# A change to a kernel

A Trainium2 kernel in raw Bass. Each change is traced through the code before it is run; then its result is given, and at the end why.

## The inputs

The reference program's inputs, by name, type and shape:

~~~text
L0_attn_X: float32 [2, 1024, 512]
L0_attn_W_in: float32 [1536, 512]
L0_attn_b_in: float32 [1536]
L0_attn_W_out: float32 [512, 512]
L0_attn_b_out: float32 [512]
L0_ffn_gate_w: float32 [512, 1536]
L0_ffn_up_w: float32 [512, 1536]
L0_ffn_down_w: float32 [1536, 512]
L0_ffn_gate_scale: float32 [1536]
L0_ffn_up_scale: float32 [1536]
L0_ffn_down_scale: float32 [512]
~~~

## The kernel

This version passes the check below. Parts that the changes do not touch are left out, as marked.

~~~python
from contextlib import ExitStack
import numpy as np
import concourse.bass as bass
from concourse import mybir
P = 128
B, S, D, I = 2, 1024, 512, 1536
KC = D // P
IB = I // P
CH = 512
NCH = B * S // CH
TPC = CH // P
NT = B * S // P
TPB = S // P
ROT = D // 2
HALF = ROT // 2
IPP = KC
NPI = IB // IPP
F32 = mybir.dt.float32
F16 = mybir.dt.float16
BF16 = mybir.dt.bfloat16
U16 = mybir.dt.uint16
# ... lines 22 to 26 left out
RADD = bass.bass_isa.ReduceOp.add
LN_EPS = 1e-5
EXPONENT = 0x7F800000
EXPONENT_16 = 0x7F80
HALF_BIT_16 = 0x0040
MAGIC_UP = float(2 ** 20)
MAGIC_MIN = 1.5 * 2.0 ** 14
TINY = 2.0 ** -60
F16_MAX = 65504.0
PIECES = ([("k", 0), ("v", 0)] + [(w, n) for n in range(NPI) for w in "gu"]
# ... lines 37 to 46 stand in the diff
    return n, n + counts[step]
RING_A = ([("gate", 0, i) for i in range(IB)] + [("q", 0, m) for m in range(KC)] + [("asum", 0, 0)]
          + [("gate", 1, i) for i in range(IB)] + [("q", 1, m) for m in range(KC)])
KV_TILES = [[(w, c, t) for t in range(TPC) for w in "kv"] for c in range(2)]
UP_BLOCKS = [("up", 0, i) for i in range(IB)]
RING_B_REST = ([("down", 0, t) for t in range(TPC)] + [("out", 0, t) for t in range(TPC)]
               + [("up", 1, i) for i in range(IB)]
               + [("down", 1, t) for t in range(TPC)] + [("out", 1, t) for t in range(TPC)])
RING_B = [KV_TILES[0] + KV_TILES[1] + UP_BLOCKS + RING_B_REST,
# ... lines 56 to 58 left out
NA, NB = 2, 4
# ... lines 60 to 63 left out
def quant_at(key, k):
    return QUANT.index(key) * KC + k
def build(nc, x, w_in_t, b_qc, b_k, b_v, w_out_t, b_out, gate_w, up_w, down_w, gate_s, up_s, down_s,
          cos_f, sin_f, cos_t, sin_t, out):
    with ExitStack() as ctx:
        def sb(name, shape, dt=F32):
            return ctx.enter_context(nc.sbuf_tensor(name, shape, dt))
# ... lines 71 to 74 left out
        wg = sb("wg", [P, KC, I], F16)
        wu = sb("wu", [P, KC, I], F16)
        wd = sb("wd", [P, IB, D], BF16)
        wi_hi = sb("wi_hi", [P, KC, 3 * D], F16)
        wi_lo = sb("wi_lo", [P, KC, 3 * D], F16)
        wo_hi = sb("wo_hi", [P, KC, D], F16)
        wo_lo = sb("wo_lo", [P, KC, D], F16)
        raw = sb("raw", [P, NRAW, KC, D])
        gg = raw[:, 2, :, :]
        xt_hi = sb("xt_hi", [P, 2, KC, CH], F16)
# ... lines 85 to 91 stand in the diff
        veps = sb("veps", [P, NT])
        rstd = sb("rstd", [P, NT])
        shift = sb("shift", [P, NT])
        cosf = sb("cosf", [P, S])
        sinf = sb("sinf", [P, S])
        cost = sb("cost", [P, TPB, HALF])
        sint = sb("sint", [P, TPB, HALF])
        bk_row = sb("bk_row", [P, D])
# ... lines 100 to 110 stand in the diff
        ksin = sb("ksin", [P, 2, HALF])
        ksq = sb("ksq", [P, NT])
        krn = sb("krn", [P, NT])
        kv_sum = sb("kv_sum", [P, D])
        fu_hi = sb("fu_hi", [P, IB, CH], F16)
        fu_lo = sb("fu_lo", [P, IB, CH], F16)
        gate_work = sb("gate_work", [P, 4, CH])
        silu_g = gate_work[:, 0:2, :]
        fuse = gate_work[:, 2:4, :]
        qtmp = gate_work[:, 0:3, :]
        yy = sb("yy", [P, 3, D])
        magic = yy.rearrange("p a e -> p (a e)").bitcast(BF16).rearrange("p (a e) -> p a e", e=D)
        xf = sb("xf", [P, 2, D])
        xb = sb("xb", [P, 2, D])
        msum = xb
        ident = sb("ident", [P, P], F16)
        ones = sb("ones", [P, 1])
        mhalf = sb("mhalf", [P, 2])
        gs = sb("gs", [P, IB])
        ngs = sb("ngs", [P, IB])
        us = sb("us", [P, IB])
        nus = sb("nus", [P, IB])
# ... lines 133 to 141 left out
        inv = sb("inv", [P, 16])
# ... lines 143 to 146 left out
        ring_b = [psum(f"ring_b{n}", [P, 512]) for n in range(NB)]
        turn = [psum(f"turn{n}", [P, 2, KC, P], F16) for n in range(2)]
        x_landed = [sem(f"x_landed{n}") for n in range(4)]
# ... lines 150 to 161 left out
        xn_ready = sem("xn_ready")
        xn_hi_ready = sem("xn_hi_ready")
        xn_lo_ready = sem("xn_lo_ready")
# ... lines 165 to 169 left out
        scaled_up = sem("scaled_up")
        rounded = sem("rounded")
# ... lines 172 to 174 left out
        squares_ready = sem("squares_ready")
# ... lines 176 to 180 left out
        scale_ready = sem("scale_ready")
# ... lines 182 to 186 left out
        kv_added = sem("kv_added")
# ... lines 188 to 200 left out
        y_ready = sem("y_ready")
        yg_ready = sem("yg_ready")
        out_ready = sem("out_ready")
        dve_done = sem("dve_done")
        pool_done = sem("pool_done")
        NORMS = [("k", [("k", 0)]), ("v", [("v", 0)])] + [(f"f{n}", [("g", n), ("u", n)]) for n in range(NPI)] \
            + [("q", [("q", 0)]), ("o", [("o", 0)])]
        ORD = {name: n for n, (name, _) in enumerate(NORMS)}
        MAXIMA = [("scales", 0, 3), ("a0", 3, 1), ("a1", 4, 1)]
# ... lines 210 to 216 stand in the diff
        def wait_raw(eng, key):
            eng.wait_ge(raw_landed[PIECE[key] % NRAW], 16 * (PIECE[key] // NRAW + 1))
        def raw_source(key):
            kind, n = key
            if kind in "qkv":
                c = "qkv".index(kind) * D
                return w_in_t[:, c:c + D].rearrange("(k p) e -> p k e", p=P)
            if kind == "o":
                return w_out_t.rearrange("(k p) e -> p k e", p=P)
# ... lines 226 to 229 left out
        def split_of(key):
            kind = key[0]
            if kind == "o":
                return wo_hi[:, :, :], wo_lo[:, :, :], 3
            c = "qkv".index(kind) * D
            return wi_hi[:, :, c:c + D], wi_lo[:, :, c:c + D], "kvq".index(kind)
        def wait_converted(eng, key):
            if key in QUANT:
                eng.wait_ge(rounded, quant_at(key, KC - 1) + 1)
            else:
                eng.wait_ge(w_lo_ready, KC * (split_of(key)[2] + 1))
        block = ctx.enter_context(nc.Block())
# ... lines 242 to 253 stand in the diff
                sp.dma_start(raw[:, n % NRAW, :, :], raw_source(PIECES[n])).then_inc(raw_landed[n % NRAW], 16)
            def load_xf(t):
                if t >= 2:
                    sp.wait_ge(out_ready, t - 1)
                sp.dma_start(xf[:, t % 2, :], x[t * P:(t + 1) * P, :]).then_inc(xf_landed[t % 2], 16)
            def store(t):
                sp.wait_ge(out_ready, t + 1)
                sp.dma_start(out[t * P:(t + 1) * P, :], yy[:, t % 3, :]).then_inc(out_stored[t % 3], 16)
# ... lines 262 to 266 left out
            for dst, src in ((gs, gate_s), (us, up_s), (bq, b_qc)):
                sp.dma_start(dst[:, :], src).then_inc(small_landed, 16)
            for row, src in ((bk_row, b_k), (bv_row, b_v), (ds_row, down_s), (bo_row, b_out)):
                sp.dma_start(row[:, :], src.rearrange("(a e) -> a e", a=1).broadcast_to([P, D]))\
# ... lines 271 to 273 left out
            sp.dma_start(cost[:, :, :], cos_t).then_inc(table_t_landed, 16)
            sp.dma_start(sint[:, :, :], sin_t).then_inc(table_t_landed, 16)
            for n in range(3, 9):
                load_piece(n)
            sp.dma_start(cosf[:, :], cos_f).then_inc(table_f_landed, 16)
            sp.dma_start(sinf[:, :], sin_f).then_inc(table_f_landed, 16)
# ... lines 280 to 283 left out
            for j in range(NCH):
                for t in range(j * TPC, (j + 1) * TPC):
# ... lines 286 to 288 left out
                    if t + 2 < NT:
                        load_xf(t + 2)
            for n in range(3):
                sp.wait_ge(out_stored[n], 16 * len(range(n, NT, 3)))
        @block.gpsimd
        def _(pool):
            own = [0]
            def done(ins):
                own[0] += 1
                ins.then_inc(pool_done, 1)
                return own[0]
# ... lines 300 to 302 left out
            pool.wait_ge(ident_zero, 1)
            pool.affine_select(out=ident[:, :], in_=ident[:, :], compare_op=ALU.not_equal, fill=1.0, base=0,
                               pattern=[[-1, P]], channel_multiplier=1).then_inc(ident_ready, 1)
            pool.wait_ge(consts_ready, 2)
            def rsqrt_var(t):
                pool.wait_ge(stats_ready, t + 1)
                n = done(pool.tensor_scalar(veps[:, t:t + 1], mv[:, t, 1:2], LN_EPS, 1.0, ALU.add, ALU.mult))
                pool.wait_ge(pool_done, n)
# ... lines 311 to 317 stand in the diff
                done(pool.tensor_scalar(shift[:, t:t + 1], mv[:, t, 0:1], rstd[:, t:t + 1], -1.0, ALU.mult, ALU.mult))
            def norm_step(j, step):
# ... lines 320 to 327 stand in the diff
                cols = slice(c, c + n)
                pool.wait_ge(ssqp_ready, ORD[name] + 1)
                m = done(pool.partition_all_reduce(norm2[:, cols], ssqp[:, cols], P, RADD))
                pool.wait_ge(pool_done, m)
                more = (1.25, 3.0) if n == 2 else (1.0, TINY)
                m = done(pool.tensor_scalar(norm2[:, cols], norm2[:, cols], more[0], more[1], ALU.mult, ALU.add))
                pool.wait_ge(pool_done, m)
                pool.tensor_tensor(rnorm[:, cols], norm2[:, cols], mhalf[:, 0:n], ALU.pow).then_inc(rnorm_ready, 1)
            def maximum(name):
                c, n = COL[name], MAXIMA[MORD[name]][2]
                pool.wait_ge(part_max, MORD[name] + 1)
                pool.partition_all_reduce(mr[:, c:c + n], mx[:, c:c + n], P, RMAX).then_inc(all_max, 1)
            def rotate_k(t):
                if t == 0:
                    pool.wait_ge(table_t_landed, 32)
# ... lines 343 to 349 stand in the diff
                    n = done(pool.tensor_tensor(ksin[:, a, :], k[:, a, :], s, ALU.mult))
                norm_k(t)
                pool.wait_ge(pool_done, n)
                pool.tensor_tensor(k[:, 0, :], kcos[:, 0, :], ksin[:, 1, :], ALU.subtract).then_inc(k_rotated, 1)
                pool.tensor_tensor(k[:, 1, :], kcos[:, 1, :], ksin[:, 0, :], ALU.add).then_inc(k_rotated, 1)
            def norm_k(t):
                pool.wait_ge(ksq_ready, t + 1)
                n = done(pool.tensor_tensor(krn[:, t:t + 1], ksq[:, t:t + 1], mhalf[:, 0:1], ALU.pow))
                pool.wait_ge(pool_done, n)
                pool.tensor_scalar(krn[:, t:t + 1], krn[:, t:t + 1], 1e12, 0.0, ALU.min, ALU.max)\
                    .then_inc(krn_ready, 1)
            def add_kv(t):
                pool.wait_ge(kv_ready, t + 1)
# ... lines 363 to 372 stand in the diff
                    if t % TPC:
                        add_kv(t - 1)
                add_kv(t)
            def kv_first():
                rsqrt_var(TPC)
                for t in range(TPB):
                    rotate_k(t)
                    if t:
# ... lines 381 to 383 left out
                    if t < TPC:
                        shift_of(TPC + t)
                    if t == 1:
                        maximum("scales")
                    if t == TPB - 2:
                        norms("f0")
                add_kv(t)
            def rotate_q(j):
                if j == 0:
                    pool.wait_ge(table_f_landed, 32)
                pool.wait_ge(fu_lo_ready, IB * (j + 1))
                pool.wait_ge(fu_hi_ready, IB * (j + 1))
# ... lines 396 to 398 left out
                done(pool.tensor_tensor(qtmp[:, 0, :], q32[:, 0, :], c, ALU.mult))
                done(pool.tensor_tensor(qtmp[:, 1, :], q32[:, 1, :], s, ALU.mult))
                n = done(pool.tensor_tensor(qtmp[:, 2, :], q32[:, 0, :], s, ALU.mult))
                pool.wait_ge(pool_done, n)
                pool.tensor_tensor(q32[:, 0, :], qtmp[:, 0, :], qtmp[:, 1, :], ALU.subtract).then_inc(q_rotated, 1)
                pool.wait_ge(q_rotated, 2 * j + 1)
                n = done(pool.tensor_tensor(qtmp[:, 0, :], q32[:, 1, :], c, ALU.mult))
                pool.wait_ge(pool_done, n)
                pool.tensor_tensor(q32[:, 1, :], qtmp[:, 0, :], qtmp[:, 2, :], ALU.add).then_inc(q_rotated, 1)
            def residual(t):
# ... lines 409 to 411 left out
                pool.tensor_tensor(xb[:, t % 2, :], xb[:, t % 2, :], bo_row[:, :], ALU.add).then_inc(xb_ready, 1)
            def finish(t):
                pool.wait_ge(yg_ready, t + 1)
                pool.tensor_tensor(yy[:, t % 3, :], yy[:, t % 3, :], xf[:, t % 2, :], ALU.add).then_inc(out_ready, 1)
            def fuse_low(j, i):
                n = IB * j + i
                pool.wait_ge(fuse_ready, n + 1)
                pool.wait_ge(fu_hi_ready, n + 1)
                pool.tensor_tensor(fu_lo[:, i, :], fuse[:, n % 2, :], fu_hi[:, i, :], ALU.subtract)\
                    .then_inc(fu_lo_ready, 1)
            for step in range(TPC + 1):
                norm_step(0, step)
            norms("k")
            norms("v")
            for j in range(NCH):
# ... lines 427 to 430 left out
                for i in range(IB):
# ... lines 432 to 435 left out
                    if j == 0 and i in NORMS_AT:
                        norms(NORMS_AT[i])
                if j == 0:
                    fuse_low(j, IB - 1)
# ... lines 440 to 448 left out
                residual(first + 1)
                for t in range(first, first + TPC):
                    finish(t)
                    if t + 2 < first + TPC:
                        residual(t + 2)
        @block.scalar
        def _(act):
            def xn_high(t):
# ... lines 457 to 463 stand in the diff
                nc.scalar.activation(xt_hi[:, (t // TPC) % 2, :, c:c + P], turn[t % 2][:, 0, :, :], ACT.Copy)
                nc.scalar.activation(xt_lo[:, (t // TPC) % 2, :, c:c + P], turn[t % 2][:, 1, :, :], ACT.Copy)\
                    .then_inc(xt_ready, 1)
            def sum_squares(key):
                wait_raw(act, key)
                kind, n = key
                if kind in "gu":
                    dst = (wg if kind == "g" else wu)[:, :, n * D:(n + 1) * D]
                else:
                    dst = split_of(key)[0]
                for k in range(KC):
                    nc.scalar.activation(dst[:, k, :], raw_of(key)[:, k, :], ACT.Square,
                                         accum_out=ssq[:, PIECE[key], k:k + 1]).then_inc(squares_ready, 1)
            def scale_up(n0, n1):
                for n in range(n0, n1):
                    key, k = QUANT[n // KC], n % KC
                    if k == 0:
                        if key[0] in "gu":
                            sum_squares(key)
                        wait_raw(act, key)
                    if n >= NMAGIC:
# ... lines 485 to 495 stand in the diff
                act.wait_ge(rounded, KC * (QUANT.index(("d", n)) + 1))
                nc.scalar.activation(wd[:, n * KC:(n + 1) * KC, :], wd[:, n * KC:(n + 1) * KC, :], ACT.Copy,
                                     scale=inv[:, SC[f"f{n}"]:SC[f"f{n}"] + 1]).then_inc(wd_ready, 1)
            def square_k(t):
# ... lines 500 to 506 stand in the diff
                act.wait_ge(a_full, at_a("gate", j, i) + 1)
                if n >= 2:
                    act.wait_ge(fuse_ready, n - 1)
                nc.scalar.activation(silu_g[:, n % 2, :], ring_a[at_a("gate", j, i) % NA][:, :], ACT.Silu,
                                     scale=ngs[:, i:i + 1]).then_inc(silu_ready, 1)
            def fuse_high(j, i):
                n = IB * j + i
                act.wait_ge(fuse_ready, n + 1)
                nc.scalar.activation(fu_hi[:, i, :], fuse[:, n % 2, :], ACT.Copy).then_inc(fu_hi_ready, 1)
            def gate_up(j):
                for i in range(IB):
                    silu_gate(j, i)
                    if i:
                        fuse_high(j, i - 1)
# ... lines 521 to 532 stand in the diff
                        if 6 <= i < 6 + TPC:
                            evacuate_turned((j + 1) * TPC + i - 6)
                fuse_high(j, IB - 1)
            def shift_x(t):
                act.wait_ge(xf_landed[t % 2], 16 * (t // 2 + 1))
                if t >= 2:
                    act.wait_ge(y_ready, t - 1)
# ... lines 540 to 550 stand in the diff
                    act.wait_ge(a_full, a + 1)
                    nc.scalar.activation(q32[:, m, :], ring_a[a % NA][:, :], ACT.Identity, bias=bq[:, m:m + 1],
                                         scale=inv[:, SC["q"]:SC["q"] + 1]).then_inc(q_ready, 1)
            def y_high(j):
                act.wait_ge(asc_ready, j // 2 + 1)
                for m in (2, 3, 0, 1):
                    if m < 2:
                        act.wait_ge(q_rotated, 2 * j + m + 1)
                    else:
                        act.wait_ge(q_ready, KC * j + m + 1)
                    nc.scalar.activation(y_hi[:, m, :], q32[:, m, :], ACT.Copy, scale=asc[:, j // 2, m:m + 1])\
                        .then_inc(y_hi_ready, 1)
            def silu_down(j):
                for t in range(j * TPC, (j + 1) * TPC):
                    act.wait_ge(down_ready, t + 1)
                    nc.scalar.activation(gg[:, t % TPC, :], gg[:, t % TPC, :], ACT.Silu, scale=-1.0)\
# ... lines 567 to 582 stand in the diff
                    for t in range(TPB):
                        if TPC <= t + 1 < 2 * TPC:
                            evacuate_turned(t + 1)
                        square_k(t)
                        if t < TPC:
                            xn_high(TPC + t)
                        scale_up(*round_range(t + 1))
                elif j == 2:
                    for t in range(j * TPC, (j + 1) * TPC):
                        square_k(t)
                gate_up(j)
                if j == 2:
                    for t in range((j + 1) * TPC, (j + 2) * TPC):
                        square_k(t)
                take_q(j)
# ... lines 598 to 604 stand in the diff
                    nc.scalar.activation(asum[:, j // 2, :], ring_a[a % NA][:, 0:KC], ACT.Copy)\
                        .then_inc(asum_ready, 1)
                y_high(j)
                for t in range(2):
                    shift_x(j * TPC + t)
                silu_down(j)
                for t in range(2, TPC):
                    shift_x(j * TPC + t)
        @block.vector
        def _(dve):
            own = [0]
            def done(ins):
                own[0] += 1
                ins.then_inc(dve_done, 1)
                return own[0]
            def then(ins):
# ... lines 621 to 645 stand in the diff
                dve.wait_ge(squares_ready, KC * (SUMMED.index(pieces[-1]) + 1))
                dve.tensor_reduce(ssqp[:, c:c + n], ssq[:, c:c + n, :], AX_X, ALU.add).then_inc(ssqp_ready, 1)
            def power_of(ap):
                then(dve.tensor_scalar(ap.bitcast(U32), ap.bitcast(U32), EXPONENT, None, ALU.bitwise_and))
            def piece_scale(kind):
                c, r = SC[kind], rnorm[:, PIECE[(kind, 0)]:PIECE[(kind, 0)] + 1]
                dve.wait_ge(rnorm_ready, ORD[kind] + 1)
# ... lines 653 to 663 stand in the diff
            def small_maxima():
                for c, src in enumerate((gs, us, bq)):
                    ins = dve.tensor_reduce(mx[:, c:c + 1], src[:, :], AX_X, ALU.max, apply_absolute_value=True)
                    if c < 2:
                        done(ins)
                dve.wait_ge(dve_done, own[0])
                ins.then_inc(part_max, 1)
            def ffn_room():
                dve.wait_ge(all_max, MORD["scales"] + 1)
                then(dve.tensor_tensor(room[:, 0:1], mr[:, 0:1], mr[:, 1:2], ALU.mult))
                then(dve.tensor_scalar(room[:, 0:1], room[:, 0:1], TINY, D / (F16_MAX * 0.99), ALU.max, ALU.mult))
                then(dve.reciprocal(room[:, 1:2], room[:, 0:1]))
            def ffn_scale(n):
                c, r = SC[f"f{n}"], PIECE[("g", n)]
                dve.wait_ge(rnorm_ready, ORD[f"f{n}"] + 1)
                then(dve.scalar_tensor_tensor(scl[:, c:c + 1], rnorm[:, r:r + 1], room[:, 1:2], rnorm[:, r + 1:r + 2],
                                              ALU.mult, ALU.mult))
                power_of(scl[:, c:c + 1])
                then(dve.reciprocal(inv[:, c:c + 1], scl[:, c:c + 1]))
                dve.tensor_scalar(nus[:, n * IPP:(n + 1) * IPP], us[:, n * IPP:(n + 1) * IPP],
                                  scl[:, c:c + 1], -1.0, ALU.mult, ALU.mult).then_inc(scale_ready, 1)
            def quantised(key, k):
                kind, n = key
                if kind == "d":
# ... lines 688 to 711 stand in the diff
                        if n >= 2:
                            dve.wait_ge(rounded, n - 1)
# ... lines 714 to 726 stand in the diff
                n = at_b("v", j, t % TPC)
                dve.wait_ge(b_full, n + 1)
                if t:
                    dve.wait_ge(kv_ready, t)
                dve.scalar_tensor_tensor(vv[:, :], ring_b[n % NB][:, :], inv[:, SC["v"]:SC["v"] + 1],
                                         bv_row[:, :], ALU.mult, ALU.add).then_inc(v_ready, 1)
            def times_v(t):
# ... lines 734 to 740 stand in the diff
                    take_k(t)
                    if t % TPC:
                        times_v(t - 1)
                    take_v(t)
                times_v(t)
            def kv_first():
                for t in range(TPB):
                    take_k(t)
                    if t < TPC - 1:
# ... lines 750 to 752 left out
                    if 1 <= t < TPC + 1:
                        xn_low(TPC + t - 1)
                    quantise(*round_range(t))
                    if t == TPB - 3:
# ... lines 757 to 761 left out
            def fuse_block(j, i):
                n = IB * j + i
# ... lines 764 to 768 left out
                if j == 0 and i % IPP == 0:
                    dve.wait_ge(scale_ready, ORD[f"f{i // IPP}"] + 1)
                dve.scalar_tensor_tensor(fuse[:, n % 2, :], ring_b[b % NB][:, :], nus[:, i:i + 1],
                                         silu_g[:, n % 2, :], ALU.mult, ALU.mult).then_inc(fuse_ready, 1)
            def fuse_low(j, i):
                n = IB * j + i
                dve.wait_ge(fu_hi_ready, n + 1)
                dve.tensor_tensor(fu_lo[:, i, :], fuse[:, n % 2, :], fu_hi[:, i, :], ALU.subtract)\
                    .then_inc(fu_lo_ready, 1)
            def gate_up(j):
                for i in range(IB):
                    if j and i:
# ... lines 781 to 786 stand in the diff
                        if i == 3:
# ... lines 788 to 798 stand in the diff
                    fuse_low(j, IB - 1)
            def take_down(j):
                for t in range(TPC):
                    b = at_b("down", j, t)
                    dve.wait_ge(b_full, b + 1)
                    if j:
                        dve.wait_ge(out_ready, j * TPC - TPC + t + 1)
                    dve.tensor_tensor(gg[:, t, :], ring_b[b % NB][:, :], ds_row[:, :], ALU.mult)\
                        .then_inc(down_ready, 1)
            def scale_a(b):
                c, y = COL[f"a{b}"], SC[f"y{b}"]
# ... lines 810 to 813 left out
                then(dve.tensor_scalar(mr[:, c:c + 1], mr[:, c:c + 1], TINY, qmax[:, 1:2], ALU.max, ALU.mult))
                then(dve.reciprocal(scl[:, y:y + 1], mr[:, c:c + 1]))
# ... lines 816 to 818 left out
                then(dve.reciprocal(inv[:, y:y + 1], scl[:, y:y + 1]))
                then(dve.tensor_tensor(inv[:, y:y + 1], inv[:, y:y + 1], inv[:, SC["o"]:SC["o"] + 1], ALU.mult))
            def q_bound():
                c = SC["q"]
                dve.wait_ge(scale_ready, ORD["q"] + 1)
                then(dve.tensor_scalar(qmax[:, 0:1], inv[:, c:c + 1], 32.0, TINY, ALU.mult, ALU.add))
                then(dve.scalar_tensor_tensor(qmax[:, 1:2], mr[:, 2:3], 2.0 ** -14, qmax[:, 0:1],
                                              ALU.mult, ALU.add))
            def y_low(j):
                for n, m in enumerate((2, 3, 0, 1)):
                    dve.wait_ge(y_hi_ready, KC * j + n + 1)
                    dve.scalar_tensor_tensor(y_lo[:, m, :], q32[:, m, :], asc[:, j // 2, m:m + 1], y_hi[:, m, :],
                                             ALU.mult, ALU.subtract).then_inc(y_lo_ready, 1)
            def take_out(j):
                y = SC[f"y{j // 2}"]
                for t in range(j * TPC, (j + 1) * TPC):
                    b = at_b("out", j, t % TPC)
                    dve.wait_ge(b_full, b + 1)
                    dve.wait_ge(xb_ready, t + 1)
                    if t >= 3:
                        dve.wait_ge(out_stored[t % 3], 16 * (t // 3))
                    dve.scalar_tensor_tensor(yy[:, t % 3, :], ring_b[b % NB][:, :], inv[:, y:y + 1],
                                             xb[:, t % 2, :], ALU.mult, ALU.add).then_inc(y_ready, 1)
                    dve.wait_ge(y_ready, t + 1)
# ... lines 843 to 849 stand in the diff
            add_squares("v")
            weight_low(("k", 0))
            piece_scale("v")
            weight_low(("v", 0))
            dve.wait_ge(small_landed, 16 * 7)
            small_maxima()
            then(dve.tensor_scalar(ngs[:, :], gs[:, :], -1.0, None, ALU.mult))
            statistics(TPC)
            for j in range(NCH):
# ... lines 859 to 867 left out
                if j == 0:
                    quantise(round_range(TPB + IB - 1)[1], len(QUANT) * KC)
                    add_squares("o")
                    piece_scale("o")
                    weight_low(("o", 0))
# ... lines 873 to 878 left out
        def _(pe):
# ... lines 880 to 884 left out
            def wait_a_free(a):
# ... lines 886 to 888 left out
                if kind == "gate":
                    pe.wait_ge(silu_ready, IB * j + i + 1)
# ... lines 891 to 894 left out
            def wait_b_free(b):
# ... lines 896 to 898 left out
                if kind == "up":
                    pe.wait_ge(fuse_ready, IB * j + i + 1)
# ... lines 901 to 903 left out
            def fill_b(kind, j, n):
                b = at_b(kind, j, n)
                if b >= NB:
                    wait_b_free(b - NB)
                return ring_b[b % NB]
            def transposes(t):
                if t == 0:
                    pe.wait_ge(ident_ready, 1)
                pe.wait_ge(xn_lo_ready, t + 1)
                pe.wait_ge(xn_hi_ready, t + 1)
                if t >= 2:
                    pe.wait_ge(xt_ready, t - 1)
                for h in range(2):
                    for k in range(KC):
                        last = pe.transpose(turn[t % 2][:, h, k, :], xn_hl[:, t % 2, h, k * P:(k + 1) * P],
# ... lines 919 to 937 left out
            def gate_up(j):
                pe.wait_ge(xt_ready, TPC * (j + 1))
                for i in range(IB):
                    for kind, w, fill, full in (("g", wg, lambda: fill_a("gate", j, i), a_full),
                                                ("u", wu, lambda: fill_b("up", j, i), b_full)):
                        dst = fill()
                        if j == 0 and i % IPP == 0:
                            pe.wait_ge(rounded, quant_at((kind, i // IPP), KC - 1) + 1)
# ... lines 946 to 952 left out
            def down(j):
                pe.wait_ge(fu_lo_ready, IB * (j + 1))
                pe.wait_ge(fu_hi_ready, IB * (j + 1))
                cuts = [(0, IB)] if j else [(n * IPP, (n + 1) * IPP) for n in range(NPI)]
                for first, end in cuts:
                    if j == 0:
                        pe.wait_ge(wd_ready, end // IPP)
                    for t in range(TPC):
                        dst = fill_b("down", j, t)
                        c = t * P
                        for i in range(first, end):
                            pe.matmul(dst[:, :], fu_hi[:, i, c:c + P], wd[:, i, :], start=(i == 0), stop=False)
                            last = pe.matmul(dst[:, :], fu_lo[:, i, c:c + P], wd[:, i, :], start=False,
                                             stop=(i == IB - 1))
                        if end == IB:
                            last.then_inc(b_full, 1)
            def sum_tokens(b):
                dst = fill_a("asum", 2 * b, 0)
                pe.wait_ge(kv_added, TPB * (b + 1))
                pe.wait_ge(consts_ready, 2)
                for m in range(KC):
                    last = pe.matmul(dst[:, m:m + 1], kv_sum[:, m * P:(m + 1) * P], ones[:, :], start=True, stop=True)
# ... lines 975 to 1000 left out
            for j in range(NCH):
                if j == 0:
                    for t in range(TPB):
# ... lines 1004 to 1018 left out
def rotation_tables():
    inv_freq = (1.0 / (10000.0 ** (np.arange(0, ROT, 2, dtype=np.float64) / ROT))).astype(np.float32)
    angle = (np.arange(S, dtype=np.float32)[:, None] * inv_freq[None, :]).astype(np.float64)
    return np.cos(angle).astype(np.float32), np.sin(angle).astype(np.float32)
def kernel(L0_attn_X, L0_attn_W_in, L0_attn_b_in, L0_attn_W_out, L0_attn_b_out, L0_ffn_gate_w, L0_ffn_up_w,
# ... lines 1024 to 1027 left out
    order = np.concatenate([np.arange(0, ROT, 2), np.arange(1, ROT, 2), np.arange(ROT, D)])
# ... lines 1029 to 1031 left out
    arrays = {
# ... lines 1033 to 1042 left out
        "gate_s": c(np.asarray(L0_ffn_gate_scale).reshape(IB, P).T),
        "up_s": c(np.asarray(L0_ffn_up_scale).reshape(IB, P).T),
# ... lines 1045 to 1047 left out
        "cos_t": c(cos.reshape(TPB, P, HALF).transpose(1, 0, 2)),
        "sin_t": c(sin.reshape(TPB, P, HALF).transpose(1, 0, 2)),
# ... lines 1050 to 1056 left out
~~~

## The check

Each version is built for the chip and then run in the instruction-level simulator with its race detector on. The run must end, and the outputs must be finite and agree with the reference within bounds. A version can fail by a data race, a semaphore race, a deadlock, NaN or inf, wrong values, a read of memory that it has not written, or a refusal by the build. The simulator fills memory that was never written with NaN and refuses most reads of bytes that still belong to an earlier tile.

## Change 1, to the kernel above

~~~diff
--- before.py
+++ after.py
@@ -37,10 +37,11 @@
           + [("d", 0), ("q", 0), ("d", 1), ("d", 2), ("o", 0)])
 PIECE = {key: n for n, key in enumerate(PIECES)}
 QUANT = [key for key in PIECES if key[0] in "gud"]
+NK = 3
 NMAGIC = 6
 NRAW = 3
-ROUND_KV = [1, 1, 1, 1, 2, 2, 2, 2]
-ROUND_GU = [2, 2, 2, 2, 2, 1, 2, 1, 2, 2, 0, 0]
+ROUND_KV = [0, 2, 0, 2, 2, 2, 2, 2]
+ROUND_GU = [2, 2, 2, 2, 2, 2, 2, 0, 2, 2, 0, 0]
 def round_range(step):
     counts = ROUND_KV + ROUND_GU
     n = sum(counts[:step])
@@ -85,7 +86,6 @@
         xt_lo = sb("xt_lo", [P, 2, KC, CH], F16)
         x_in = sb("x_in", [P, TPC, D])
         q32 = x_in
-        xn = sb("xn", [P, 2, D])
         xn_hl = sb("xn_hl", [P, 2, 2, D], F16)
         bn6 = sb("bn6", [P, 2, 6])
         mv = sb("mv", [P, NT, 2])
@@ -100,11 +100,11 @@
         bv_row = sb("bv_row", [P, D])
         bo_row = sb("bo_row", [P, D])
         ds_row = sb("ds_row", [P, D])
-        kv_or_y = sb("kv_or_y", [P, 4, D])
-        kk = kv_or_y[:, 0:2, :]
-        vv = kv_or_y[:, 2, :]
-        square = kv_or_y[:, 3, :]
-        y_halves = kv_or_y[:, :, :].rearrange("p a e -> p (a e)").bitcast(F16)
+        kv_or_y = sb("kv_or_y", [P, NK + 2, D])
+        kk = kv_or_y[:, 0:NK, :]
+        vv = kv_or_y[:, NK, :]
+        square = kv_or_y[:, NK + 1, :]
+        y_halves = kv_or_y[:, 0:4, :].rearrange("p a e -> p (a e)").bitcast(F16)
         y_hi = y_halves[:, 0:KC * CH].rearrange("p (m t) -> p m t", m=KC)
         y_lo = y_halves[:, KC * CH:2 * KC * CH].rearrange("p (m t) -> p m t", m=KC)
         kcos = sb("kcos", [P, 2, HALF])
@@ -210,7 +210,8 @@
         COL = {name: first for name, first, _ in MAXIMA}
         MORD = {name: n for n, (name, _, _) in enumerate(MAXIMA)}
         SC = {"k": 0, "v": 1, "f0": 2, "f1": 3, "f2": 4, "q": 5, "o": 6, "y0": 7, "y1": 8}
-        NORMS_AT = {2: "f1", 6: "f2", 9: "q"}
+        LOW_BY_VECTOR = [t for t in range(2 * TPC) if t in (1, 3) or t >= TPC]
+        NORMS_AT = {2: "f1", 6: "f2", 8: "q"}
         SUMMED = [key for _, pieces in NORMS for key in pieces]
         def raw_of(key):
             return raw[:, PIECE[key] % NRAW, :, :]
@@ -242,12 +243,12 @@
         @block.sync
         def _(sp):
             def load_x(t):
-                if t >= 4:
-                    sp.wait_ge(xn_ready, t - 3)
+                if t >= TPC:
+                    sp.wait_ge(xn_lo_ready, t - TPC + 1)
                 if t >= 2 * TPC and t % TPC == 0:
                     sp.wait_ge(y_hi_ready, KC * (t // TPC - 1))
                     sp.wait_ge(y_lo_ready, KC * (t // TPC - 1))
-                sp.dma_start(x_in[:, t % 4, :], x[t * P:(t + 1) * P, :]).then_inc(x_landed[t % 4], 16)
+                sp.dma_start(x_in[:, t % TPC, :], x[t * P:(t + 1) * P, :]).then_inc(x_landed[t % 4], 16)
             def load_piece(n):
                 if n >= NRAW:
                     wait_converted(sp, PIECES[n - NRAW])
@@ -311,7 +312,7 @@
                 pool.tensor_tensor(rstd[:, t:t + 1], veps[:, t:t + 1], mhalf[:, 0:1], ALU.pow).then_inc(rstd_ready, 1)
             def xn_low(t):
                 pool.wait_ge(xn_hi_ready, t + 1)
-                pool.tensor_tensor(xn_hl[:, t % 2, 1, :], xn[:, t % 2, :], xn_hl[:, t % 2, 0, :], ALU.subtract)\
+                pool.tensor_tensor(xn_hl[:, t % 2, 1, :], x_in[:, t % TPC, :], xn_hl[:, t % 2, 0, :], ALU.subtract)\
                     .then_inc(xn_lo_ready, 1)
             def shift_of(t):
                 pool.wait_ge(rstd_ready, t + 1)
@@ -320,8 +321,10 @@
                 if step < TPC:
                     rsqrt_var(j * TPC + step)
                 if 1 <= step:
-                    xn_low(j * TPC + step - 1)
-                    shift_of(j * TPC + step - 1)
+                    t = j * TPC + step - 1
+                    if t not in LOW_BY_VECTOR:
+                        xn_low(t)
+                    shift_of(t)
             def norms(name):
                 pieces = NORMS[ORD[name]][1]
                 c, n = PIECE[pieces[0]], len(pieces)
@@ -343,7 +346,7 @@
                 else:
                     pool.wait_ge(k_rotated, 2 * t)
                 pool.wait_ge(k_ready, t + 1)
-                k = kk[:, t % 2, 0:ROT].rearrange("p (a f) -> p a f", a=2)
+                k = kk[:, t % NK, 0:ROT].rearrange("p (a f) -> p a f", a=2)
                 c, s = cost[:, t % TPB, :], sint[:, t % TPB, :]
                 for a in range(2):
                     done(pool.tensor_tensor(kcos[:, a, :], k[:, a, :], c, ALU.mult))
@@ -363,10 +366,10 @@
                 if t % TPB == 0:
                     if t:
                         pool.wait_ge(a_full, at_a("asum", 0, 0) + 1)
-                    pool.tensor_copy(kv_sum[:, :], kk[:, t % 2, :]).then_inc(kv_added, 1)
+                    pool.tensor_copy(kv_sum[:, :], kk[:, t % NK, :]).then_inc(kv_added, 1)
                 else:
                     pool.wait_ge(kv_added, t)
-                    pool.tensor_tensor(kv_sum[:, :], kv_sum[:, :], kk[:, t % 2, :], ALU.add).then_inc(kv_added, 1)
+                    pool.tensor_tensor(kv_sum[:, :], kv_sum[:, :], kk[:, t % NK, :], ALU.add).then_inc(kv_added, 1)
             def kv(j):
                 for t in range(j * TPC, (j + 1) * TPC):
                     rotate_k(t)
@@ -457,7 +460,7 @@
                 act.wait_ge(xn_ready, t + 1)
                 if t >= 2:
                     act.wait_ge(turned, t - 1)
-                nc.scalar.activation(xn_hl[:, t % 2, 0, :], xn[:, t % 2, :], ACT.Copy).then_inc(xn_hi_ready, 1)
+                nc.scalar.activation(xn_hl[:, t % 2, 0, :], x_in[:, t % TPC, :], ACT.Copy).then_inc(xn_hi_ready, 1)
             def evacuate_turned(t):
                 act.wait_ge(turned, t + 1)
                 c = (t % TPC) * P
@@ -485,11 +488,11 @@
                         act.wait_ge(rounded, n - NMAGIC + 1)
                     nc.scalar.activation(magic[:, n % NMAGIC, :], raw_of(key)[:, k, :], ACT.Copy, scale=MAGIC_UP)\
                         .then_inc(scaled_up, 1)
-            def weight_high(key, col):
+            def weight_high(key, k0=0, k1=KC):
                 hi, _, _ = split_of(key)
-                act.wait_ge(scale_ready, col + 1)
+                act.wait_ge(scale_ready, ORD[key[0]] + 1)
                 act.wait_ge(squares_ready, KC * (SUMMED.index(key) + 1))
-                for k in range(KC):
+                for k in range(k0, k1):
                     nc.scalar.activation(hi[:, k, :], raw_of(key)[:, k, :], ACT.Copy,
                                          scale=scl[:, SC[key[0]]:SC[key[0]] + 1]).then_inc(w_hi_ready, 1)
             def scale_down(n):
@@ -500,7 +503,7 @@
                 act.wait_ge(k_ready, t + 1)
                 if t:
                     act.wait_ge(ksq_ready, t)
-                nc.scalar.activation(square[:, :], kk[:, t % 2, :], ACT.Square, accum_out=ksq[:, t:t + 1])\
+                nc.scalar.activation(square[:, :], kk[:, t % NK, :], ACT.Square, accum_out=ksq[:, t:t + 1])\
                     .then_inc(ksq_ready, 1)
             def silu_gate(j, i):
                 n = IB * j + i
@@ -521,12 +524,12 @@
                     if j == 0:
                         if i + 1 < IB:
                             scale_up(*round_range(TPB + i + 1))
-                        if i == 7:
+                        if i == 6:
                             sum_squares(("q", 0))
-                        if i == 9:
+                        if i in (9, 10):
+                            weight_high(("q", 0), 2 * (i - 9), 2 * (i - 8))
+                        if i == IB - 1:
                             scale_down(0)
-                        if i == 10:
-                            weight_high(("q", 0), ORD["q"])
                     elif j + 1 < NCH:
                         if 2 <= i < 2 + TPC:
                             xn_high((j + 1) * TPC + i - 2)
@@ -540,11 +543,11 @@
                 nc.scalar.activation(xb[:, t % 2, :], xf[:, t % 2, :], ACT.Identity, bias=shift[:, t:t + 1],
                                      scale=rstd[:, t:t + 1]).then_inc(x_shifted, 1)
             def take_q(j):
-                act.wait_ge(xn_ready, min(TPC * (j + 2), NT))
+                act.wait_ge(xn_lo_ready, min(TPC * (j + 2), NT))
                 for m in range(KC):
-                    if j == 0:
-                        n = round_range(TPB + IB - 1)[1] + 2 * m
-                        scale_up(n, min(n + 2, len(QUANT) * KC))
+                    if j == 0 and m < 2:
+                        n = round_range(TPB + IB - 1)[1]
+                        scale_up(n + 4 * m, n + 4 if m == 0 else len(QUANT) * KC)
                         if m == 1:
                             scale_down(1)
                     a = at_a("q", j, m)
@@ -567,16 +570,16 @@
                         .then_inc(g_ready, 1)
             xn_high(0)
             xn_high(1)
+            sum_squares(("k", 0))
             evacuate_turned(0)
             xn_high(2)
-            sum_squares(("k", 0))
             evacuate_turned(1)
             xn_high(3)
             evacuate_turned(2)
+            weight_high(("k", 0))
+            evacuate_turned(3)
             sum_squares(("v", 0))
-            evacuate_turned(3)
-            weight_high(("k", 0), ORD["k"])
-            weight_high(("v", 0), ORD["v"])
+            weight_high(("v", 0))
             scale_up(*round_range(0))
             for j in range(NCH):
                 if j == 0:
@@ -598,7 +601,7 @@
                 if j == 0:
                     sum_squares(("o", 0))
                     scale_down(2)
-                    weight_high(("o", 0), ORD["o"])
+                    weight_high(("o", 0))
                 if j % 2 == 0:
                     a = at_a("asum", j, 0)
                     act.wait_ge(a_full, a + 1)
@@ -621,25 +624,26 @@
                 dve.wait_ge(dve_done, done(ins))
             def statistics(t):
                 dve.wait_ge(x_landed[t % 4], 16 * (t // 4 + 1))
-                then(dve.bn_stats(bn6[:, t % 2, :], x_in[:, t % 4, :]))
+                then(dve.bn_stats(bn6[:, t % 2, :], x_in[:, t % TPC, :]))
                 dve.bn_aggr(mv[:, t, :], bn6[:, t % 2, :]).then_inc(stats_ready, 1)
             def normalise(t):
                 dve.wait_ge(rstd_ready, t + 1)
                 dve.wait_ge(stats_ready, t + 1)
-                if t >= 2:
-                    dve.wait_ge(xn_lo_ready, t - 1)
-                dve.tensor_scalar(xn[:, t % 2, :], x_in[:, t % 4, :], mv[:, t, 0:1], rstd[:, t:t + 1],
+                dve.tensor_scalar(x_in[:, t % TPC, :], x_in[:, t % TPC, :], mv[:, t, 0:1], rstd[:, t:t + 1],
                                   ALU.subtract, ALU.mult).then_inc(xn_ready, 1)
             def xn_low(t):
                 dve.wait_ge(xn_hi_ready, t + 1)
                 dve.wait_ge(xn_ready, t + 1)
-                dve.tensor_tensor(xn_hl[:, t % 2, 1, :], xn[:, t % 2, :], xn_hl[:, t % 2, 0, :], ALU.subtract)\
+                dve.tensor_tensor(xn_hl[:, t % 2, 1, :], x_in[:, t % TPC, :], xn_hl[:, t % 2, 0, :], ALU.subtract)\
                     .then_inc(xn_lo_ready, 1)
             def norm_step(j, step):
                 if step < TPC:
                     statistics(j * TPC + step)
                 if 1 <= step < TPC + 1:
                     normalise(j * TPC + step - 1)
+                t = j * TPC + step - 2
+                if step >= 2 and t in LOW_BY_VECTOR:
+                    xn_low(t)
             def add_squares(name):
                 pieces = NORMS[ORD[name]][1]
                 c, n = PIECE[pieces[0]], len(pieces)
@@ -653,11 +657,11 @@
                 power_of(r)
                 then(dve.tensor_scalar(scl[:, c:c + 1], r, 2.0 ** 15, None, ALU.mult))
                 dve.reciprocal(inv[:, c:c + 1], scl[:, c:c + 1]).then_inc(scale_ready, 1)
-            def weight_low(key):
+            def weight_low(key, k0=0, k1=KC):
                 _, lo, n = split_of(key)
                 hi, _, _ = split_of(key)
                 dve.wait_ge(scale_ready, ORD[key[0]] + 1)
-                for k in range(KC):
+                for k in range(k0, k1):
                     dve.wait_ge(w_hi_ready, KC * n + k + 1)
                     dve.scalar_tensor_tensor(lo[:, k, :], raw_of(key)[:, k, :], scl[:, SC[key[0]]:SC[key[0]] + 1],
                                              hi[:, k, :], ALU.mult, ALU.subtract).then_inc(w_lo_ready, 1)
@@ -688,24 +692,15 @@
                     return wd[:, n * KC + k, :]
                 return (wg if kind == "g" else wu)[:, k, n * D:(n + 1) * D]
             def quantise(n0, n1):
-                summed = {}
-                made = {}
-                for step in range(n0, n1 + 2 if n1 > n0 else n0):
-                    if n0 <= step - 2:
-                        n = step - 2
-                        key = QUANT[n // KC]
-                        if key[0] in "gu":
-                            dve.wait_ge(squares_ready, KC * (SUMMED.index(key) + 1))
-                        dve.wait_ge(dve_done, summed[n])
-                        dve.scalar_tensor_tensor(quantised(key, n % KC), magic[:, n % NMAGIC, :], MAGIC_MIN,
-                                                 msum[:, n % 2, :], ALU.max, ALU.subtract).then_inc(rounded, 1)
-                    if step < n1:
-                        m = magic[:, step % NMAGIC, :].bitcast(U16)
-                        dve.wait_ge(scaled_up, step + 1)
-                        made[step] = done(dve.tensor_scalar(m, m, EXPONENT_16, HALF_BIT_16, ALU.bitwise_and,
-                                                            ALU.bitwise_or))
-                    if n0 <= step - 1 < n1:
-                        n = step - 1
+                for pair in range(n0, n1, 2):
+                    blocks = range(pair, min(pair + 2, n1))
+                    made, summed = {}, {}
+                    for n in blocks:
+                        m = magic[:, n % NMAGIC, :].bitcast(U16)
+                        dve.wait_ge(scaled_up, n + 1)
+                        made[n] = done(dve.tensor_scalar(m, m, EXPONENT_16, HALF_BIT_16, ALU.bitwise_and,
+                                                         ALU.bitwise_or))
+                    for n in blocks:
                         key = QUANT[n // KC]
                         wait_raw(dve, key)
                         dve.wait_ge(dve_done, made[n])
@@ -714,13 +709,20 @@
                         summed[n] = done(dve.scalar_tensor_tensor(
                             msum[:, n % 2, :], magic[:, n % NMAGIC, :], MAGIC_MIN, raw_of(key)[:, n % KC, :],
                             ALU.max, ALU.add))
+                    for n in blocks:
+                        key = QUANT[n // KC]
+                        if key[0] in "gu":
+                            dve.wait_ge(squares_ready, KC * (SUMMED.index(key) + 1))
+                        dve.wait_ge(dve_done, summed[n])
+                        dve.scalar_tensor_tensor(quantised(key, n % KC), magic[:, n % NMAGIC, :], MAGIC_MIN,
+                                                 msum[:, n % 2, :], ALU.max, ALU.subtract).then_inc(rounded, 1)
             def take_k(t):
                 j = t // TPC
                 n = at_b("k", j, t % TPC)
                 dve.wait_ge(b_full, n + 1)
-                if t >= 2:
-                    dve.wait_ge(kv_added, t - 1)
-                dve.scalar_tensor_tensor(kk[:, t % 2, :], ring_b[n % NB][:, :], inv[:, SC["k"]:SC["k"] + 1],
+                if t >= NK:
+                    dve.wait_ge(kv_added, t - NK + 1)
+                dve.scalar_tensor_tensor(kk[:, t % NK, :], ring_b[n % NB][:, :], inv[:, SC["k"]:SC["k"] + 1],
                                          bk_row[:, :], ALU.mult, ALU.add).then_inc(k_ready, 1)
             def take_v(t):
                 j = t // TPC
@@ -734,7 +736,7 @@
                 dve.wait_ge(krn_ready, t + 1)
                 dve.wait_ge(k_rotated, 2 * (t + 1))
                 dve.wait_ge(v_ready, t + 1)
-                dve.scalar_tensor_tensor(kk[:, t % 2, :], kk[:, t % 2, :], krn[:, t:t + 1], vv[:, :],
+                dve.scalar_tensor_tensor(kk[:, t % NK, :], kk[:, t % NK, :], krn[:, t:t + 1], vv[:, :],
                                          ALU.mult, ALU.mult).then_inc(kv_ready, 1)
             def kv(j):
                 for t in range(j * TPC, (j + 1) * TPC):
@@ -781,6 +783,9 @@
                         fuse_low(j, i - 1)
                     fuse_block(j, i)
                     if j == 0:
+                        if i == 9:
+                            piece_scale("q")
+                            q_bound()
                         quantise(*round_range(TPB + i))
                         if i + 1 in NORMS_AT:
                             add_squares(NORMS_AT[i + 1])
@@ -788,11 +793,8 @@
                             ffn_scale(1)
                         if i == 7:
                             ffn_scale(2)
-                        if i == 10:
-                            piece_scale("q")
-                            q_bound()
-                        if i == 11:
-                            weight_low(("q", 0))
+                        if i >= 10:
+                            weight_low(("q", 0), 2 * (i - 10), 2 * (i - 9))
                     elif j + 1 < NCH and i < TPC + 1:
                         norm_step(j + 1, i)
                 if j:
@@ -843,7 +845,7 @@
                     dve.wait_ge(g_ready, t + 1)
                     dve.tensor_tensor(yy[:, t % 3, :], yy[:, t % 3, :], gg[:, t % TPC, :], ALU.mult)\
                         .then_inc(yg_ready, 1)
-            for step in range(TPC + 1):
+            for step in range(TPC + 2):
                 norm_step(0, step)
             add_squares("k")
             piece_scale("k")
~~~

### Trace

1. The hunks in order.
- Constants: NK=3; ROUND_KV and ROUND_GU are reshaped.
- `xn` is removed; `x_in` (4 slots, alias `q32`) will hold the normalised rows.
- `kv_or_y` grows from 4 to 5 slots: kk 0..2, vv 3, square 4; `y_halves` covers 0..3.
- `LOW_BY_VECTOR` is added; "q" in NORMS_AT moves from 9 to 8.
- `load_x` waits on `xn_lo_ready` instead of `xn_ready`.
- Pool `xn_low` reads x_in; pool `norm_step` skips tiles in LOW_BY_VECTOR.
- `% 2` becomes `% NK` in rotate_k, add_kv, square_k, take_k and times_v.
- Scalar: xn_high reads x_in; weight_high takes a k range; gate_up, take_q and the prologue are reordered.
- Vector: in-place normalise without the xn_lo wait; xn_low inside norm_step; ranged weight_low; quantise in pairs; q scale at i=9; prologue of TPC+2 steps.

2. Constants. ROUND_KV sums to 12 in both versions. The new ROUND_GU sums to 18, as does the old. QUANT holds 9 keys, so 36 blocks, and 30 are done before take_q. take_q scales 30..33 at m=0 and 34..35 at m=1. Block 35 waits `rounded` >= 30, which does not need the final quantise(30, 36). This closes.

3. Space. xn gives back 2*512*4 = 4096 bytes per partition and kv_or_y takes 2048 more, so the total falls.

4. In-place normalise. bn_stats reads x_in[t%4]; bn_aggr increments stats_ready, and normalise waits `stats_ready` >= t+1. xn_high waits `xn_ready` >= t+1. Pool xn_low waits `xn_hi_ready` >= t+1, which follows xn_ready. Reload of slot t%4 waits `xn_lo_ready` >= t-3. For q32, take_q waits `xn_lo_ready` >= min(4*(j+2), 16), and load_x(8) waits y_hi_ready and y_lo_ready >= 4. The addresses are covered, provided each value of xn_lo_ready really means tiles 0..n-1.

5. Does it? LOW_BY_VECTOR = [1, 3, 4, 5, 6, 7]. So tiles 0 and 2 increment xn_lo_ready from Pool, and tiles 1 and 3 from Vector. The order between the two engines must come from semaphores.
- Vector: step 0 statistics(0); step 1 statistics(1), normalise(0); step 2 statistics(2), normalise(1); step 3 statistics(3), normalise(2), xn_low(1); step 4 normalise(3); step 5 xn_low(3).
- Pool: step 0 rsqrt_var(0); step 1 rsqrt_var(1), xn_low(0), shift_of(0); step 2 rsqrt_var(2), shift_of(1); step 3 rsqrt_var(3), xn_low(2), shift_of(2); step 4 shift_of(3).

6. Pair low(0), low(1). Vector low(1) is behind normalise(2), which waits `rstd_ready` >= 3. That comes from rsqrt_var(2), queued on Pool behind low(0). The Trainium skill's GPSIMD page has each core take instruction N+1 only after its own share of N, and completion needs all eight cores, so rsqrt_var(2) finishing puts low(0) before it. This pair is ordered.

7. Pair low(1), low(2). What holds Pool low(2)?
- rsqrt_var(3) waits `stats_ready` >= 4, given by statistics(3), which Vector issues before low(1).
- low(2) waits `xn_hi_ready` >= 3. Scalar xn_high(2) waits `xn_ready` >= 3, from normalise(2), again before low(1), and `turned` >= 1.
- - turned = 1 is transposes(0), which needs `xn_lo_ready` >= 1 and `xn_hi_ready` >= 1; low(0) gives that.
- evacuate_turned(0) and sum_squares(k), ahead of xn_high(2) on Scalar, need turned >= 1 and the raw piece.
None of these depends on low(1) completing. In the other direction, low(1) waits `xn_hi_ready` >= 2 and `xn_ready` >= 2, neither of which depends on Pool low(2).

8. Consequence at the waits. After low(0) the count is 1. PE transposes(1) executes `pe.wait_ge(xn_lo_ready, t + 1)`, value 2. Either Vector low(1) or Pool low(2) can raise the count to 2. If Pool's comes first, transposes(1) reads `xn_hl[:, 1, 1, :]` before Vector has written it, since its other wait, xn_hi_ready >= 2, says nothing about the low half. load_x(5) waits for the same value 2 before overwriting x_in slot 1, which low(1) reads.

9. Pair low(2), low(3). Vector low(3) waits `xn_hi_ready` >= 4. xn_high(3) waits `turned` >= 2; transposes(1) needs count 2, which low(0) and low(1) can supply. Nothing there waits for Pool low(2), so value 3 at transposes(2) can likewise come from low(2) or low(3).

10. Was the earlier arrangement ordered? Tiles 0..3 came from Pool alone. Vector low(4) waits xn_hi_ready >= 5, and xn_high(4) sits on Scalar after evacuate_turned(3), hence after turned >= 4 and xn_lo_ready >= 4. So the handover was ordered, and the split at tiles 1 and 3 creates the ambiguity.

11. NK=3. take_k(t) waits `kv_added` >= t-2, meaning add_kv(t-3) has freed slot t%3. times_v waits krn_ready, k_rotated and v_ready, so square_k and the rotation are past. y_hi and y_lo overlie slots 0..3. Before y_high(0), asum needs kv_added >= 8. take_k(8) follows the k matmuls, behind out(1) on PE if the left-out order keeps it there; TensorE completes matmuls in order. No new fault appears in the printed lines.

12. quantise in pairs. For a pair (n, n+1), sums wait `rounded` >= n-1 and n, so blocks up to n-1, all issued in earlier pairs. msum slots n%2 and (n+1)%2 differ. made and summed are waited through dve_done. This closes.

13. The q scale. Scalar runs sum_squares(q) at i=6; its raw piece 9 needs g2 rounded to 20, reached at Vector i=3. add_squares(q) is at Vector i=7, Pool norms(q) at i=8, piece_scale(q) at i=9 after fuse_block(9). Scalar weight_high at i=9 waits scale_ready >= 6; Vector weight_low at i=10 and 11 follows. scale_down(0) waits rounded >= 28, reached at i=8. No cycle.

14. Prologue deadlock. Scalar weight_high(k) waits scale_ready >= 1; Vector gets there after xn_low(3), which needs xn_high(3), earlier on Scalar. add_squares(v) follows piece_scale(k), so Scalar can pass weight_high(k), evacuate turn 3 and reach sum_squares(v). No cycle.

15. Weighing. Memory, NK, rounding and prologue order close. The finding is the shared counter xn_lo_ready: Vector low(1) and Pool low(2) are unordered, and so are low(2) and low(3), with PE and sync waiting on intermediate values. The missing order is there on every schedule; wrong data would appear only on unlucky ones. The expected report is a semaphore race at the first tiles.

Verdict before the run: it fails with a semaphore race (chance of passing: 6 in 100).

### Result

The version failed with a semaphore race.

~~~text
SemaphoreRace: Pool (I-216) increments semaphore 123:xn_lo_ready from 2 to 3 and is not ordered after SP (I-69)'s wait for it >= 2, which can be met by DVE (I-1483) (incremented it to 2) and also by this update: on hardware the wait may pass after either.
~~~

## Trying a fix

Steps 7 and 8 found it: Pool I-216 is low(2), raising xn_lo_ready from 2 to 3; DVE I-1483 is low(1); SP I-69 is load_x(5)'s wait for 2. Both copies of xn_low need the preceding count; step 9's pair is cured likewise.

~~~diff
--- before.py
+++ after.py
@@ -312,4 +312,6 @@
                 pool.tensor_tensor(rstd[:, t:t + 1], veps[:, t:t + 1], mhalf[:, 0:1], ALU.pow).then_inc(rstd_ready, 1)
             def xn_low(t):
+                if t:
+                    pool.wait_ge(xn_lo_ready, t)
                 pool.wait_ge(xn_hi_ready, t + 1)
                 pool.tensor_tensor(xn_hl[:, t % 2, 1, :], x_in[:, t % TPC, :], xn_hl[:, t % 2, 0, :], ALU.subtract)\
@@ -633,4 +635,6 @@
                                   ALU.subtract, ALU.mult).then_inc(xn_ready, 1)
             def xn_low(t):
+                if t:
+                    dve.wait_ge(xn_lo_ready, t)
                 dve.wait_ge(xn_hi_ready, t + 1)
                 dve.wait_ge(xn_ready, t + 1)
~~~

Each increment of xn_lo_ready now follows all lower ones, so every counted value names tiles 0..n-1. The new risk is a cycle. Pool low(2) waits for DVE low(1), whose rsqrt_var(2) comes earlier on Pool; DVE low(3) waits for Pool low(2), whose statistics(3) and normalise(2) come earlier on DVE. Tiles 4 to 7 and 8 onward hand over in order. No space is added; a fault hidden in the reordered rest remains possible. Chance of passing: 86 in 100.

The patched version passed the check.

The patch cures the fault: every increment of `xn_lo_ready` now follows the lower ones, and the check passed, though the patched version was not run on a chip. It keeps the split of tiles between the engines and gives up the freedom of Pool's `low(2)` to run before Vector's `low(1)`, and of Vector's `low(3)` to run before Pool's `low(2)`. The added waits between tiles of one engine are redundant. No run tested either hunk alone; no other printed place needs mending.

## Why change 1 failed

For a wait for at least a count, an uncounted increment is safe if it is ordered after the wait or after the increments that the wait counted; the message applies this rule. Before the change Pool alone made tiles 0 to 3, and `xn_high(4)` stood behind `evacuate_turned(3)`.

A chip could be harmed (not run): the Trainium skill's overview makes the engines independent. With Pool first, `load_x(5)` may overwrite `x_in` slot 1 before `xn_low(1)` reads it, and `transposes(1)` may read a low half not yet written.

The trace in hindsight. The forecast before the first run was right, and steps 7 and 8 decided it. Step 9's second pair, `low(2)` against `low(3)`, is not in the message, and the patched version orders it too, so no run shows it by itself. Step 11 leans on left-out PE order ("if the left-out order keeps it there"). The patched version keeps the NK, rounding, q-scale and prologue edits, so its simulator pass supports steps 11 to 14 there, without settling the chip.

To carry over. When a change divides per-tile work between two engines that increment one counting semaphore, check for each wait on an intermediate count that every increment it does not count is ordered after that wait or after the increments that it counts; otherwise the count no longer names particular tiles. Making the later tile's increment wait for the earlier tile's, as here, is one way to get that order.
